# A change to a kernel

A Trainium2 kernel in Tile for eight cores. Each change is traced through the code before it is run; then its result is given, and at the end why.

## The inputs

From the reference program:

~~~python
kernel_name = 'mk_early_fusion_d1_tok_img768_r4_aaea8b'
~~~

The reference program's inputs, by name, type and shape, before any split over the cores:

~~~text
x: bfloat16 [8, 3, 96, 96]
txt: bfloat16 [8, 128, 192]
L0_tok_proj_w: bfloat16 [192, 768]
L0_tok_proj_b: bfloat16 [192]
L0_tok_pos_embed: bfloat16 [1, 36, 192]
L0_attn_e: bfloat16 [2, 512, 192]
L0_attn_p: bfloat16 [2, 512, 192]
L0_attn_ln_w: bfloat16 [192]
L0_attn_W_qk: bfloat16 [12, 192]
L0_attn_W_o: bfloat16 [192, 2304]
L0_attn_wte: bfloat16 [50257, 192]
L0_ffn_ln_w: bfloat16 [192]
L0_ffn_w_router: bfloat16 [192, 16]
L0_ffn_wi: bfloat16 [16, 192, 768]
L0_ffn_wo: bfloat16 [16, 768, 192]
~~~

## The kernel

This version passes the check below.

~~~python
import math
import concourse.bass as bass
from concourse import mybir
C8 = ("core_a", "core_b", "hbm")
BF = mybir.dt.bfloat16
F16 = mybir.dt.float16
F32 = mybir.dt.float32
ALU = mybir.AluOpType
ACTF = mybir.ActivationFunctionType
AX = mybir.AxisListType.X
E = 192
H = 12
NEXP = 16
V = 50257
NW = 9408
G8 = [list(range(8))]
EPS1, EPS2 = 1e-5, 1e-6
def input_shard_spec():
    return {
        "x": (C8, None, None, None),
        "txt": (C8, None, None),
        "L0_attn_W_o": (None, C8),
        "L0_attn_wte": (None, C8),
        "L0_ffn_wi": (C8, None, None),
        "L0_ffn_wo": (C8, None, None),
    }
def kernel(tc, ins, outs):
    nc = tc.nc
    out = outs[0]
    V_, A_, P_, T_, S_ = nc.vector, nc.scalar, nc.gpsimd, nc.tensor, nc.sync
    with tc.sbuf_pool(name="sb", bufs=1) as sb, tc.psum_pool(name="pw_", bufs=3) as pw_, tc.psum_pool(name="ps_", bufs=3) as ps_, tc.psum_pool(name="pa_", bufs=2) as pa_:
        def st(shape, dt, name):
            return sb.tile(shape, dt, name=name)
        def ps(shape, dt, name, tag="w"):
            return {"w": pw_, "s": ps_, "a": pa_}[tag].tile(shape, dt, name=name, tag=tag)
        xs = st([48, 6, 96], BF, "xs")
        H_b = st([128, E], BF, "hb")
        rows = st([14, E], BF, "rows")
        pw = st([96, 2, 768], BF, "pw")
        wo_n = st([96, 2, 288], BF, "wo_n")
        pos = st([36, E], BF, "pos")
        pb = st([1, E], BF, "pb")
        rt = st([96, 2, NEXP], BF, "rt")
        lnf_row = st([128, E], BF, "lnf_row")
        S_.dma_start(out=H_b[:], in_=ins["txt"][0])
        A_.dma_start(out=rows[0:12, :], in_=ins["L0_attn_W_qk"][:, :])
        for c in range(3):
            (S_, A_, S_)[c].dma_start(out=xs[16 * c : 16 * c + 16], in_=ins["x"][0, c].rearrange("(h q) w -> q h w", q=16))
        A_.dma_start(out=rows[12:13, :], in_=ins["L0_attn_ln_w"][:].unsqueeze(0))
        S_.dma_start(out=pw[:], in_=ins["L0_tok_proj_w"][:].rearrange("(j p) d -> p j d", p=96))
        A_.dma_start(out=wo_n[:], in_=ins["L0_attn_W_o"][:].rearrange("(j p) d -> p j d", p=96))
        A_.preload_act_table_set("natural_log_exp_and_others")
        S_.dma_start(out=rows[13:14, :], in_=ins["L0_ffn_ln_w"][:].unsqueeze(0))
        S_.dma_start(out=pos[:], in_=ins["L0_tok_pos_embed"][0])
        S_.dma_start(out=pb[:], in_=ins["L0_tok_proj_b"][:].unsqueeze(0))
        wte = ins["L0_attn_wte"][:].rearrange("r c -> (r c)")
        wt = st([128, NW], BF, "wt")
        wtv = wte[0 : 128 * NW].rearrange("(p f) -> p f", p=128)
        NWC = [0, 2400, 4800, 7200, NW]
        for i in range(4):
            S_.dma_start(out=wt[:, NWC[i] : NWC[i + 1]], in_=wtv[:, NWC[i] : NWC[i + 1]])
        wt2 = st([81, 24], BF, "wt2")
        S_.dma_start(out=wt2[:], in_=wte[128 * NW : V * 24].rearrange("(p f) -> p f", p=81))
        S_.dma_start(out=rt[:], in_=ins["L0_ffn_w_router"][:].rearrange("(k p) e -> p k e", p=96))
        wi = st([96, 2, 2, 768], BF, "wi")
        S_.dma_start(out=wi[:], in_=ins["L0_ffn_wi"][:].rearrange("e (k p) f -> p e k f", p=96))
        wo = st([128, 2, 6, E], BF, "wo")
        S_.dma_start(out=wo[:], in_=ins["L0_ffn_wo"][:].rearrange("e (f p) d -> p e f d", p=128))
        S_.dma_start(out=lnf_row[:], in_=ins["L0_ffn_ln_w"][:].partition_broadcast(128))
        ones = st([128, 128], BF, "ones")
        V_.memset(ones[:], 1.0)
        ident = st([128, 128], BF, "ident")
        P_.affine_select(ident[:], ones[:], pattern=[[-1, 128]], compare_op=ALU.is_equal, fill=0.0, base=0, channel_multiplier=1)
        epsc = st([128, 3], F32, "epsc")
        for i, v in enumerate((1e-10 / (1 + EPS1), 1e-5, 1e-11 / (1 + EPS2))):
            V_.memset(epsc[:, i : i + 1], v)
        zeros = st([128, 128], BF, "zeros")
        V_.memset(zeros[:], 0.0)
        mask = st([128, 128], BF, "mask")
        P_.affine_select(mask[:], zeros[:], pattern=[[-1, 128]], compare_op=ALU.is_ge, fill=-1e30, base=0, channel_multiplier=1)
        nreg = st([128, 2], F32, "nreg")
        P_.iota(nreg[:], pattern=[[36, 2]], base=1, channel_multiplier=1, allow_small_or_imprecise_dtypes=True)
        rps = ps([96, 2, 14], BF, "rps")
        for k in range(2):
            T_.transpose(rps[:, k, :], rows[:, k * 96 : k * 96 + 96], ident[0:14, 0:14])
        cols = st([96, 2, 14], F32, "cols")
        V_.tensor_copy(cols[:], rps[:])
        w2 = st([96, 2, H], F32, "w2")
        V_.tensor_mul(w2[:], cols[:, :, 0:H], cols[:, :, 12:13].to_broadcast([96, 2, H]))
        A_.activation(w2[:], w2[:], ACTF.Square, scale=float((1.0 / math.sqrt(E)) ** 0.5 * (1 + EPS1) ** -0.5))
        lnAs = st([96, 2], F32, "lnAs")
        V_.tensor_scalar(lnAs[:], cols[:, :, 12], float((1 + EPS1) ** -0.5), None, ALU.mult)
        xhT = st([96, 2, 164], BF, "xhT")
        vT = st([96, 2, 164], BF, "vT")
        qw = st([96, 2, H, 164], BF, "qw")
        def stats(src, n, dst, name):
            s6 = st([128, 6], F32, "s6" + name)
            V_.bn_stats(s6[0:n], src)
            V_.bn_aggr(dst, s6[0:n])
        def layernorm1(c, n, src):
            mv = st([128, 2], F32, f"mv{c}")
            stats(src, n, mv[0:n], f"a{c}")
            rs = st([128, 1], F32, f"rs{c}")
            A_.activation(rs[0:n], mv[0:n, 1:2], ACTF.Ln, bias=epsc[0:n, 0:1])
            A_.activation(rs[0:n], rs[0:n], ACTF.Exp, scale=-0.5)
            xh = st([128, E], BF, f"xh{c}")
            V_.tensor_scalar(xh[0:n], src, mv[0:n, 0:1], rs[0:n], ALU.subtract, ALU.mult)
            xtp = ps([96, 2, 128], BF, "xtp")
            lo, hi = (36, 164) if c else (0, 36)
            for k in range(2):
                T_.transpose(xtp[:, k, 0:n], xh[0:n, k * 96 : k * 96 + 96], ident[0:n, 0:n])
            V_.tensor_copy(xhT[:, :, lo:hi], xtp[:, :, 0:n])
            for k in range(2):
                A_.mul(vT[:, k, lo:hi], xtp[:, k, 0:n], lnAs[:, k : k + 1])
        def make_qw(lo, hi, hs):
            nh = hs.stop - hs.start
            V_.tensor_tensor(
                qw[:, :, hs, lo:hi],
                xhT[:, :, lo:hi].unsqueeze(2).to_broadcast([96, 2, nh, hi - lo]),
                w2[:, :, hs].unsqueeze(3).to_broadcast([96, 2, nh, hi - lo]),
                ALU.mult,
            )
        xp = st([48, 576], BF, "xp")
        xpv = xp[:].rearrange("p (w h v) -> p w h v", w=16, h=6)
        V_.tensor_copy(xpv[:, 0:10], xs[:].rearrange("p h (v w) -> p w h v", w=16)[:, 0:10])
        P_.tensor_copy(xpv[:, 10:16], xs[:].rearrange("p h (v w) -> p w h v", w=16)[:, 10:16])
        layernorm1(1, 128, H_b[:])
        xT = st([96, 2, 4, 36], BF, "xT")
        xps = ps([96, 2, 4, 3, 12], F32, "xps")
        for hf in range(2):
            for th in range(3):
                T_.matmul(xps[:, hf, :, th, :].rearrange("p f c -> p c f"), xp[:, th * 192 + hf * 96 : th * 192 + hf * 96 + 96], ident[0:48, 0:48], start=True, stop=True)
        for hf in range(2):
            (V_.tensor_copy if hf else A_.copy)(
                xT[:, hf].rearrange("p d (c r) -> p d c r", r=3),
                xps[:, hf].rearrange("p f t c -> p (f t) c").rearrange("p (r d) c -> p d c r", d=4),
            )
        wop = ps([96, 3, E], BF, "wop")
        for m in range(3):
            for j in range(2):
                T_.transpose(wop[:, m, j * 96 : j * 96 + 96], wo_n[:, j, m * 96 : m * 96 + 96], ident[0:96, 0:96])
        wol = st([96, 3 * E], BF, "wol")
        A_.copy(wol[:], wop[:].rearrange("p m d -> p (m d)"))
        woT = st([96, 8, 3 * E], BF, "woT")
        with tc.collective(replica_groups=G8, shared_outs=[woT[:]], sems=1) as cc:
            (recv,) = cc.sems
            inc = cc.remote_dma_broadcast_einops(woT[:], wol[:], remote_sem=recv, repeat="R p f -> S p R f")
            cc.wait_inc(recv, inc, acquire=[woT[:]])
        woh = woT[:].rearrange("p r f -> p (r f)").rearrange("p (h k d) -> p h k d", h=H, k=2)
        projT = st([96, 8, E], BF, "projT")
        for g in range(2):
            pt = ps([96, 4, E], BF, "pt")
            for c in range(4):
                for j in range(2):
                    T_.transpose(pt[:, c, j * 96 : j * 96 + 96], pw[:, j, (4 * g + c) * 96 : (4 * g + c + 1) * 96], ident[0:96, 0:96])
            A_.copy(projT[:, 4 * g : 4 * g + 4, :], pt[:])
        hA = ps([36, E], F32, "hA", "a")
        T_.matmul(hA[:], ident[0:36, 0:36], pos[:], start=True, stop=False)
        T_.matmul(hA[:], ones[0:1, 0:36], pb[:], start=False, stop=False)
        for db in range(4):
            for hf in range(2):
                T_.matmul(hA[:], xT[:, hf, db, :], projT[:, db * 2 + hf, :], start=False, stop=(db == 3 and hf == 1))
        make_qw(36, 164, slice(0, 3))
        make_qw(36, 164, slice(3, 6))
        layernorm1(0, 36, hA[:])
        Hh = st([128, E], F32, "Hh")
        A_.copy(Hh[0:36, :], hA[:])
        make_qw(0, 36, slice(0, 6))
        make_qw(0, 36, slice(6, 12))
        make_qw(36, 164, slice(6, 9))
        make_qw(36, 164, slice(9, 12))
        PB = st([128, H, 164], BF, "PB")
        nm = st([128, H], F32, "nm")
        lB = st([128, H], F32, "lB")
        rB = st([128, H], F32, "rB")
        def scoresB(g):
            sB = ps([128, 3, 164], F32, "sB", "s")
            hs = slice(3 * g, 3 * g + 3)
            T_.matmul(sB[:, :, 36:164], ident[:], mask[:].unsqueeze(1).to_broadcast([128, 3, 128]), start=True, stop=False)
            for k in range(2):
                T_.matmul(sB[:, :, 36:164], xhT[:, k, 36:164], qw[:, k, hs, 36:164], start=False, stop=(k == 1))
            for k in range(2):
                T_.matmul(sB[:, :, 0:36], xhT[:, k, 36:164], qw[:, k, hs, 0:36], start=(k == 0), stop=(k == 1))
            V_.tensor_reduce(nm[:, hs], sB[:], axis=AX, op=ALU.max, negate=True)
            for i in range(3):
                h = 3 * g + i
                A_.activation(PB[:, h, :], sB[:, i, :], ACTF.Exp, bias=nm[:, h : h + 1], accum_out=lB[:, h : h + 1])
            V_.reciprocal(rB[:, hs], lB[:, hs])
            for i in range(3):
                h = 3 * g + i
                V_.tensor_scalar(PB[:, h, :], PB[:, h, :], rB[:, h : h + 1], None, ALU.mult)
        def scoresA():
            sA = ps([36, H, 36], F32, "sA")
            for k in range(2):
                T_.matmul(sA[:], xhT[:, k, 0:36], qw[:, k, :, 0:36], start=(k == 0), stop=False)
            T_.matmul(sA[:], ident[0:36, 0:36], mask[0:36, 0:36].unsqueeze(1).to_broadcast([36, H, 36]), start=False, stop=True)
            mA = st([36, H], F32, "mA")
            V_.tensor_reduce(mA[:], sA[:], axis=AX, op=ALU.max)
            tA = st([36, H, 36], F32, "tA")
            V_.tensor_tensor(tA[:], sA[:], mA[:].unsqueeze(2).to_broadcast([36, H, 36]), ALU.subtract)
            PA = st([36, H, 36], BF, "PA")
            A_.activation(PA[:], tA[:], ACTF.Exp)
            lA = st([36, H], F32, "lA")
            V_.tensor_reduce(lA[:], PA[:], axis=AX, op=ALU.add)
            V_.reciprocal(lA[:], lA[:])
            PAn = st([36, H, 36], BF, "PAn")
            P_.tensor_tensor(PAn[:], PA[:], lA[:].unsqueeze(2).to_broadcast([36, H, 36]), ALU.mult)
            return PAn
        U = [st([36, H, E], BF, "UA"), st([128, H, E], BF, "UB")]
        def makeU(c, g):
            n, lo, hi = ((36, 0, 36), (128, 36, 164))[c]
            up = ps([128, 2, E], F32, "up")
            for k in range(2):
                T_.matmul(up[0:n], vT[:, k, lo:hi], woh[:, 2 * g : 2 * g + 2, k, :], start=(k == 0), stop=(k == 1))
            if g % 2 or c == 0:
                V_.tensor_copy(U[c][:, 2 * g : 2 * g + 2, :], up[0:n])
            else:
                A_.copy(U[c][:, 2 * g : 2 * g + 2, :], up[0:n])
        wacc = ps([128, 20, 24], F32, "wacc", "a")
        def wte_sum(i0, i1):
            for i in range(i0, i1):
                a, b = i * 480, min(NW, i * 480 + 480)
                T_.matmul(wacc[:].rearrange("p a b -> p (a b)")[:, 0 : b - a], ones[:], wt[:, a:b], start=(i == 0), stop=False)
        scoresB(0)
        scoresB(1)
        PAn = scoresA()
        scoresB(2)
        for g in range(2):
            makeU(1, g)
        wte_sum(0, 5)
        scoresB(3)
        for g in range(2, 6):
            makeU(1, g)
        for g in range(6):
            makeU(0, g)
        wte_sum(5, 15)
        PTA = st([36, H, 164], BF, "PTA")
        PTB = st([128, H, 128], BF, "PTB")
        def transP(g):
            hs = slice(3 * g, 3 * g + 3)
            ptb = ps([128, 3, 128], BF, "ptb", "s")
            for i in range(3):
                T_.transpose(ptb[:, i, :], PB[:, 3 * g + i, 36:164], ident[:])
            pta = ps([36, 3, 164], BF, "pta", "s")
            for i in range(3):
                T_.transpose(pta[:, i, 36:164], PB[:, 3 * g + i, 0:36], ident[:])
            for i in range(3):
                T_.transpose(pta[:, i, 0:36], PAn[:, 3 * g + i, :], ident[0:36, 0:36])
            V_.tensor_copy(PTB[:, hs, :], ptb[:])
            A_.copy(PTA[:, hs, :], pta[:])
        aAB = ps([128, 2, E], F32, "aAB", "a")
        def attend(g):
            for h in range(3 * g, 3 * g + 3):
                T_.matmul(aAB[:, 1, :], PTB[:, h, :], U[1][:, h, :], start=(h == 0), stop=False)
            for h in range(3 * g, 3 * g + 3):
                T_.matmul(aAB[:, 1, :], PTA[:, h, 36:164], U[0][:, h, :], start=False, stop=False)
            for h in range(3 * g, 3 * g + 3):
                T_.matmul(aAB[0:36, 0, :], PTA[:, h, 0:36], U[0][:, h, :], start=False, stop=False)
        transP(0)
        transP(1)
        wte_sum(15, 20)
        T_.matmul(wacc[:, 0, :], ones[0:81, :], wt2[:], start=False, stop=True)
        av = st([128, 24], F32, "av")
        V_.tensor_reduce(av[:], wacc[:].rearrange("p a b -> p b a"), axis=AX, op=ALU.add)
        avb = st([128, 24], BF, "avb")
        V_.tensor_scalar(avb[:], av[:], -1.0 / V, None, ALU.mult)
        avg = st([128, 8, 24], BF, "avg")
        with tc.collective(replica_groups=G8, shared_outs=[avg[:]], sems=1) as cc:
            (recv,) = cc.sems
            inc = cc.remote_dma_broadcast_einops(avg[:], avb[:], remote_sem=recv, repeat="R p f -> S p R f")
            cc.wait_inc(recv, inc, acquire=[avg[:]])
        attend(0)
        transP(2)
        attend(1)
        transP(3)
        attend(2)
        attend(3)
        avp = ps([96, 2], F32, "avp")
        for k in range(2):
            T_.matmul(avp[:, k : k + 1], avg[0:1].rearrange("p r f -> p (r f)")[:, k * 96 : k * 96 + 96], ones[0:1, 0:1], start=True, stop=True)
        avc = st([96, 2], BF, "avc")
        V_.tensor_copy(avc[:], avp[:])
        crp = ps([1, 2, E], F32, "crp")
        for g in range(6):
            for k in range(2):
                T_.matmul(crp[:], avc[:, k : k + 1], woh[:, 2 * g : 2 * g + 2, k, :], start=(g == 0 and k == 0), stop=(g == 5 and k == 1))
        cr = st([1, 2, E], BF, "cr")
        V_.tensor_copy(cr[:], crp[:])
        for i in range(2):
            T_.matmul(aAB[0:36, 0, :], ones[0:1, 0:36], cr[:, i, :], start=False, stop=False)
        for i in range(2):
            T_.matmul(aAB[:, 1, :], ones[0:1, :], cr[:, i, :], start=False, stop=(i == 1))
        tri = st([128, 128], BF, "tri")
        P_.affine_select(tri[:], ones[:], pattern=[[1, 128]], compare_op=ALU.is_ge, fill=0.0, base=0, channel_multiplier=-1)
        iota = st([128, 1024], F16, "iota")
        P_.iota(iota[:], pattern=[[1, 1024]], base=0, channel_multiplier=0, allow_small_or_imprecise_dtypes=True)
        tab = st([1, 8, 2], F16, "tab")
        P_.iota(tab[:], pattern=[[64, 8], [512, 2]], base=-1, channel_multiplier=0, allow_small_or_imprecise_dtypes=True)
        thr = st([128, 2, 8, 2], F32, "thr")
        P_.iota(thr[:], pattern=[[0, 2], [64, 8], [512, 2]], base=64, channel_multiplier=0, allow_small_or_imprecise_dtypes=True)
        onesh = st([1, 128], F16, "onesh")
        P_.memset(onesh[:], 1.0)
        identh = st([128, 128], F16, "identh")
        P_.tensor_copy(identh[:], ident[:])
        jrow = st([1, 64], BF, "jrow")
        P_.iota(jrow[:].rearrange("o (a c) -> o a c", a=16), pattern=[[1, 16], [16, 4]], base=0, channel_multiplier=0, allow_small_or_imprecise_dtypes=True)
        iR = st([64, 16], F32, "iR")
        P_.iota(iR[:], pattern=[[64, 16]], base=0, channel_multiplier=0, allow_small_or_imprecise_dtypes=True)
        sel = st([128, 2, 2, 82], BF, "sel")
        P_.memset(sel[:], 1.0)
        for c, off in ((0, 0), (1, 36)):
            P_.affine_select(sel[:, c], sel[:, c], pattern=[[-1, 2], [-2, 82]], compare_op=ALU.is_equal, fill=0.0, base=off, channel_multiplier=1)
        mv = st([128, 2, 2], F32, "mvb")
        P_.memset(mv[:], 1.0)
        hc = st([128, 2, E], BF, "hc")
        P_.memset(hc[:, 0, :], 0.0)
        V_.reciprocal(nreg[:], nreg[:])
        jps = ps([64, 1], F32, "jps")
        T_.matmul(jps[:], jrow[:], ones[0:1, 0:1], start=True, stop=True)
        jv = st([64, 16], F32, "jv")
        V_.tensor_scalar(jv[:], iR[:], jps[:, 0:1], None, ALU.add)
        lnF = [cols[:, k, 13:14] for k in range(2)]
        rts = st([96, 2, NEXP], BF, "rts")
        for k in range(2):
            V_.tensor_scalar(rts[:, k, :], rt[:, k, :], lnF[k], None, ALU.mult)
        lnFs = st([96, 2], F32, "lnFs")
        V_.tensor_scalar(lnFs[:], cols[:, :, 13], float((1 + EPS2) ** -0.5), None, ALU.mult)
        V_.tensor_scalar(lnf_row[:], lnf_row[:], float((1 + EPS2) ** -0.5), None, ALU.mult)
        h2 = st([128, 2, E], F32, "h2")
        for c, n, src in ((1, 128, H_b[:]), (0, 36, Hh[0:36, :])):
            V_.scalar_tensor_tensor(h2[0:n, c, :], aAB[0:n, c, :], nreg[0:n, c : c + 1], src, ALU.mult, ALU.add)
            stats(h2[0:n, c, :], n, mv[0:n, c, :], f"b{c}")
            V_.tensor_scalar(hc[0:n, c, :], h2[0:n, c, :], mv[0:n, c, 0:1], None, ALU.subtract)
        rr = st([128, 2, 2], F32, "rr")
        for i in range(2):
            A_.activation(rr[:, i, :], mv[:, :, 1], ACTF.Ln, bias=epsc[:, i + 1 : i + 2])
        A_.activation(rr[:], rr[:], ACTF.Exp, scale=-0.5)
        nzp = ps([96, 2, 256], BF, "nzp")
        nzT = st([96, 2, 256], BF, "nzT")
        for k in range(2):
            for c in (1, 0):
                T_.transpose(nzp[:, k, c * 128 : c * 128 + 128], hc[:, c, k * 96 : k * 96 + 96], ident[:])
            (V_.tensor_copy, A_.copy)[k](nzT[:, k, :], nzp[:, k, :])
        lg = ps([128, 2, NEXP], F32, "lg")
        for c in range(2):
            for k in range(2):
                T_.matmul(lg[:, c, :], nzT[:, k, c * 128 : c * 128 + 128], rts[:, k, :], start=(k == 0), stop=(k == 1))
        mx = st([128, 2], F32, "mx")
        V_.tensor_reduce(mx[:], lg[:], axis=AX, op=ALU.max)
        mxb = mx[:].unsqueeze(2).to_broadcast([128, 2, NEXP])
        oh = st([128, 2, NEXP], BF, "oh")
        V_.tensor_tensor(oh[:], lg[:], mxb, ALU.is_equal)
        prp = ps([128, 2, NEXP], F32, "prp")
        tabr = tab[:].rearrange("o a b -> o (a b)")
        T_.matmul(prp[:], onesh[:], tabr.unsqueeze(1).to_broadcast([1, 2, NEXP]), start=True, stop=False)
        T_.matmul(prp[:, 0, :], tri[0:36, :], oh[0:36, 0, :], start=False, stop=False)
        T_.matmul(prp[:, 1, :], ones[0:36, :], oh[0:36, 0, :], start=False, stop=False)
        T_.matmul(prp[:, 1, :], tri[:], oh[:, 1, :], start=False, stop=True)
        g_ = st([128, 2, NEXP], F32, "g_")
        V_.tensor_tensor(g_[:], prp[:], thr[:].rearrange("p c a b -> p c (a b)"), ALU.is_ge)
        V_.scalar_tensor_tensor(g_[:], g_[:], 4096.0, prp[:], ALU.mult, ALU.add)
        V_.tensor_tensor(g_[:], g_[:], oh[:], ALU.mult)
        slot = st([128, 2], F32, "slot")
        V_.tensor_reduce(slot[:], g_[:], axis=AX, op=ALU.add)
        D = [st([36, 1024], BF, "DA"), st([128, 1024], BF, "DB")]
        xd = st([96, 2, 8, 2, 64], BF, "xd")
        xr = st([96, 2, 8, 2, 64], BF, "xr")
        for e in range(2):
            for c, n in ((1, 128), (0, 36)):
                V_.tensor_scalar(D[c][:, e * 512 : e * 512 + 512], iota[0:n, e * 512 : e * 512 + 512], slot[0:n, c : c + 1], rr[0:n, 1, c : c + 1], ALU.is_equal, ALU.mult)
            for k in range(2):
                xdp = ps([96, 8, 64], F32, "xdp", "s")
                T_.matmul(xdp[:], hc[:, 1, k * 96 : k * 96 + 96], D[1][:, e * 512 : e * 512 + 512], start=True, stop=False)
                T_.matmul(xdp[:], hc[0:36, 0, k * 96 : k * 96 + 96], D[0][:, e * 512 : e * 512 + 512], start=False, stop=True)
                if k:
                    A_.mul(xd[:, e, :, k, :], xdp[:], lnFs[:, k : k + 1])
                else:
                    V_.tensor_scalar(xd[:, e, :, k, :], xdp[:], lnFs[:, k : k + 1], None, ALU.mult)
            with tc.collective(replica_groups=G8, shared_outs=[xr[:, e]], sems=1) as cc:
                (recv,) = cc.sems
                inc = cc.remote_dma_broadcast_einops(
                    xr[:, e].rearrange("p r k j -> p r (k j)"), xd[:, e].rearrange("p r k j -> p r (k j)"), remote_sem=recv, rearrange="R p S f -> S p R f"
                )
                cc.wait_inc(recv, inc, acquire=[xr[:, e]])
        ls = st([128, 2, NEXP], F32, "ls")
        V_.tensor_tensor(ls[:], lg[:], mxb, ALU.subtract)
        p = st([128, 2], F32, "p")
        for c in range(2):
            A_.activation(ls[:, c, :], ls[:, c, :], ACTF.Exp, scale=rr[:, 1, c : c + 1], accum_out=p[:, c : c + 1])
        V_.reciprocal(p[:], p[:])
        slh = st([128, 2], F16, "slh")
        V_.tensor_copy(slh[:], slot[:])
        ph = st([128, 2], F16, "ph")
        V_.tensor_copy(ph[:], p[:])
        slp = ps([64, 2, 164], F32, "slp")
        for i, row in ((0, slh), (1, ph)):
            for c, n, lo, hi in ((0, 36, 0, 36), (1, 128, 36, 164)):
                T_.matmul(slp[:, i, lo:hi], row[0:n, c : c + 1].to_broadcast([n, 64]), identh[0:n, 0:n], start=True, stop=True)
        sls = st([64, 2, 164], F16, "sls")
        V_.tensor_copy(sls[:], slp[:])
        DT = st([64, 16, 164], BF, "DT")
        for r in range(16):
            V_.scalar_tensor_tensor(DT[:, r, :], sls[:, 0, :], jv[:, r : r + 1], sls[:, 1, :], ALU.is_equal, ALU.mult)
        pu = st([128, 2], F32, "pu")
        V_.scalar_tensor_tensor(pu[:], slot[:], 2048.0, p[:], ALU.is_gt, ALU.mult)
        V_.tensor_mul(pu[:], pu[:], rr[:, 1, :])
        base = st([128, 2, 2, E], BF, "base")
        for c, n in ((0, 36), (1, 128)):
            u = st([128, E], F32, f"u{c}")
            P_.tensor_mul(u[0:n], hc[0:n, c, :], lnf_row[0:n])
            V_.scalar_tensor_tensor(u[0:n], u[0:n], pu[0:n, c : c + 1], h2[0:n, c, :], ALU.mult, ALU.add)
            zz = st([128, E], F32, f"zz{c}")
            V_.tensor_scalar(zz[0:n], h2[0:n, c, :], mv[0:n, c, 0:1], rr[0:n, 0, c : c + 1], ALU.subtract, ALU.mult)
            P_.tensor_add(u[0:n], u[0:n], zz[0:n])
            P_.tensor_copy(base[0:n, c, 0, :], u[0:n])
            P_.tensor_sub(base[0:n, c, 1, :], u[0:n], base[0:n, c, 0, :])
        cp = ps([82, 2, E], F32, "cp", "a")
        hT = st([128, 2, 6, 4, 8, 16], BF, "hT")
        rsend = st([128, 2, 4, E], BF, "rsend")
        ret = st([64, 2, 8, E], BF, "ret")
        for e in range(2):
            for f in range(6):
                hp = ps([128, 8, 64], F32, "hp", "s")
                for k in range(2):
                    T_.matmul(hp[:], wi[:, e, k, f * 128 : f * 128 + 128], xr[:, e, :, k, :], start=(k == 0), stop=(k == 1))
                o = hT[:, e, f].rearrange("p q b c -> p b q c")
                i_ = hp[:].rearrange("p b (q c) -> p b q c", q=4)
                if f % 2:
                    V_.tensor_scalar(o, i_, 0.0, None, ALU.max)
                else:
                    A_.activation(o, i_, ACTF.Relu)
            for q in range(4):
                yp = ps([128, E], F32, "yp")
                for f in range(6):
                    T_.matmul(yp[:], hT[:, e, f, q], wo[:, e, f, :], start=(f == 0), stop=(f == 5))
                if q % 2:
                    V_.tensor_copy(rsend[:, e, q, :], yp[:])
                else:
                    A_.copy(rsend[:, e, q, :], yp[:])
            with tc.collective(replica_groups=G8, shared_outs=[ret[:, e]], sems=1) as cc:
                (recv,) = cc.sems
                inc = cc.remote_dma_broadcast_einops(
                    ret[:, e], rsend[:, e], remote_sem=recv, rearrange="R (S a) b c -> S (a b) R c"
                )
                cc.wait_inc(recv, inc, acquire=[ret[:, e]])
        for par in range(2):
            i = 0
            for lh in range(2):
                for c, n in ((0, 36), (1, 128)):
                    T_.matmul(cp[:, par, :], sel[0:n, c, par, :], base[0:n, c, lh, :], start=(i == 0 and par == 0), stop=False)
                    i += 1
        dtv = DT[:].rearrange("p r (i c) -> p r c i", c=2)
        for e in range(2):
            for par in range(2):
                for r in range(8):
                    T_.matmul(cp[:, par, :], DT[:, 8 * e + r, par : 164 : 2], ret[:, e, r, :], start=False, stop=(e == 1 and r == 7 and par == 1))
        fin = st([82, 2, E], BF, "fin")
        A_.copy(fin[:, 0, :], cp[:, 0, :])
        V_.tensor_copy(fin[:, 1, :], cp[:, 1, :])
        gF = st([82, 8, 2 * E], BF, "gF")
        with tc.collective(replica_groups=G8, shared_outs=[gF[:]], sems=1) as cc:
            (recv,) = cc.sems
            inc = cc.remote_dma_broadcast_einops(gF[:], fin[:].rearrange("p c d -> p (c d)"), remote_sem=recv, repeat="R p f -> S p R f")
            cc.wait_inc(recv, inc, acquire=[gF[:]])
        ov = out.rearrange("b (i c) e -> i b (c e)", c=2)
        S_.dma_start(out=ov[:, 0:4], in_=gF[:, 0:4])
        A_.dma_start(out=ov[:, 4:8], in_=gF[:, 4:8])
~~~

## The check

Each version is built for the chip and then run in the instruction-level simulator with its race detector on. The run must end, and the outputs must be finite and agree with the reference within bounds. A version can fail by a data race, a semaphore race, a deadlock, NaN or inf, wrong values, a read of memory that it has not written, or a refusal by the build. The simulator fills memory that was never written with NaN and refuses most reads of bytes that still belong to an earlier tile. Tile gives a tile its slot at its first write; tiles of one tag take their slots in the order in which the code first writes them, while other ready work may be reordered; a deadlock over slots is found when the kernel is built.

## Change 1, to the kernel above

~~~diff
--- before.py
+++ after.py
@@ -29,44 +29,44 @@
     out = outs[0]
     V_, A_, P_, T_, S_ = nc.vector, nc.scalar, nc.gpsimd, nc.tensor, nc.sync
     with tc.sbuf_pool(name="sb", bufs=1) as sb, tc.psum_pool(name="pw_", bufs=3) as pw_, tc.psum_pool(name="ps_", bufs=3) as ps_, tc.psum_pool(name="pa_", bufs=2) as pa_:
+        ms = tc.manual_schedule(engines={mybir.EngineType.PE, mybir.EngineType.Pool})
+        ms.__enter__()
         def st(shape, dt, name):
             return sb.tile(shape, dt, name=name)
         def ps(shape, dt, name, tag="w"):
             return {"w": pw_, "s": ps_, "a": pa_}[tag].tile(shape, dt, name=name, tag=tag)
+        def warm(n):
+            junk = ps([128, 480], F32, "junk", "s")
+            for i in range(n):
+                T_.matmul(junk[:], ones[:], wt[:, i * 480 : i * 480 + 480], start=True, stop=True)
         xs = st([48, 6, 96], BF, "xs")
         H_b = st([128, E], BF, "hb")
-        rows = st([14, E], BF, "rows")
+        rows = st([13, E], BF, "rows")
+        rows_f = st([1, E], BF, "rows_f")
         pw = st([96, 2, 768], BF, "pw")
         wo_n = st([96, 2, 288], BF, "wo_n")
         pos = st([36, E], BF, "pos")
         pb = st([1, E], BF, "pb")
         rt = st([96, 2, NEXP], BF, "rt")
         lnf_row = st([128, E], BF, "lnf_row")
-        S_.dma_start(out=H_b[:], in_=ins["txt"][0])
-        A_.dma_start(out=rows[0:12, :], in_=ins["L0_attn_W_qk"][:, :])
-        for c in range(3):
-            (S_, A_, S_)[c].dma_start(out=xs[16 * c : 16 * c + 16], in_=ins["x"][0, c].rearrange("(h q) w -> q h w", q=16))
-        A_.dma_start(out=rows[12:13, :], in_=ins["L0_attn_ln_w"][:].unsqueeze(0))
-        S_.dma_start(out=pw[:], in_=ins["L0_tok_proj_w"][:].rearrange("(j p) d -> p j d", p=96))
-        A_.dma_start(out=wo_n[:], in_=ins["L0_attn_W_o"][:].rearrange("(j p) d -> p j d", p=96))
-        A_.preload_act_table_set("natural_log_exp_and_others")
-        S_.dma_start(out=rows[13:14, :], in_=ins["L0_ffn_ln_w"][:].unsqueeze(0))
-        S_.dma_start(out=pos[:], in_=ins["L0_tok_pos_embed"][0])
-        S_.dma_start(out=pb[:], in_=ins["L0_tok_proj_b"][:].unsqueeze(0))
+        def xload(q, c):
+            q.dma_start(out=xs[16 * c : 16 * c + 16], in_=ins["x"][0, c].rearrange("(h q) w -> q h w", q=16))
         wte = ins["L0_attn_wte"][:].rearrange("r c -> (r c)")
         wt = st([128, NW], BF, "wt")
         wtv = wte[0 : 128 * NW].rearrange("(p f) -> p f", p=128)
         NWC = [0, 2400, 4800, 7200, NW]
-        for i in range(4):
-            S_.dma_start(out=wt[:, NWC[i] : NWC[i + 1]], in_=wtv[:, NWC[i] : NWC[i + 1]])
-        wt2 = st([81, 24], BF, "wt2")
-        S_.dma_start(out=wt2[:], in_=wte[128 * NW : V * 24].rearrange("(p f) -> p f", p=81))
-        S_.dma_start(out=rt[:], in_=ins["L0_ffn_w_router"][:].rearrange("(k p) e -> p k e", p=96))
-        wi = st([96, 2, 2, 768], BF, "wi")
-        S_.dma_start(out=wi[:], in_=ins["L0_ffn_wi"][:].rearrange("e (k p) f -> p e k f", p=96))
-        wo = st([128, 2, 6, E], BF, "wo")
-        S_.dma_start(out=wo[:], in_=ins["L0_ffn_wo"][:].rearrange("e (f p) d -> p e f d", p=128))
-        S_.dma_start(out=lnf_row[:], in_=ins["L0_ffn_ln_w"][:].partition_broadcast(128))
+        def wload(i):
+            return S_.dma_start(out=wt[:, NWC[i] : NWC[i + 1]], in_=wtv[:, NWC[i] : NWC[i + 1]])
+        xload(S_, 0)
+        xload(A_, 1)
+        xload(S_, 2)
+        P_.dma_start(out=rows[0:12, :], in_=ins["L0_attn_W_qk"][:, :])
+        A_.dma_start(out=pw[:], in_=ins["L0_tok_proj_w"][:].rearrange("(j p) d -> p j d", p=96))
+        S_.dma_start(out=H_b[:], in_=ins["txt"][0])
+        A_.preload_act_table_set("natural_log_exp_and_others")
+        P_.dma_start(out=rows[12:13, :], in_=ins["L0_attn_ln_w"][:].unsqueeze(0))
+        S_.dma_start(out=wo_n[:], in_=ins["L0_attn_W_o"][:].rearrange("(j p) d -> p j d", p=96))
+        wload(0)
         ones = st([128, 128], BF, "ones")
         V_.memset(ones[:], 1.0)
         ident = st([128, 128], BF, "ident")
@@ -80,16 +80,22 @@
         P_.affine_select(mask[:], zeros[:], pattern=[[-1, 128]], compare_op=ALU.is_ge, fill=-1e30, base=0, channel_multiplier=1)
         nreg = st([128, 2], F32, "nreg")
         P_.iota(nreg[:], pattern=[[36, 2]], base=1, channel_multiplier=1, allow_small_or_imprecise_dtypes=True)
-        rps = ps([96, 2, 14], BF, "rps")
-        for k in range(2):
-            T_.transpose(rps[:, k, :], rows[:, k * 96 : k * 96 + 96], ident[0:14, 0:14])
-        cols = st([96, 2, 14], F32, "cols")
-        V_.tensor_copy(cols[:], rps[:])
+        P_.dma_start(out=pos[:], in_=ins["L0_tok_pos_embed"][0])
+        P_.dma_start(out=pb[:], in_=ins["L0_tok_proj_b"][:].unsqueeze(0))
+        P_.dma_start(out=rows_f[:], in_=ins["L0_ffn_ln_w"][:].unsqueeze(0))
+        P_.dma_start(out=rt[:], in_=ins["L0_ffn_w_router"][:].rearrange("(k p) e -> p k e", p=96))
+        P_.dma_start(out=lnf_row[:], in_=ins["L0_ffn_ln_w"][:].partition_broadcast(128))
+        cols = st([96, 2, 13], F32, "cols")
         w2 = st([96, 2, H], F32, "w2")
-        V_.tensor_mul(w2[:], cols[:, :, 0:H], cols[:, :, 12:13].to_broadcast([96, 2, H]))
-        A_.activation(w2[:], w2[:], ACTF.Square, scale=float((1.0 / math.sqrt(E)) ** 0.5 * (1 + EPS1) ** -0.5))
         lnAs = st([96, 2], F32, "lnAs")
-        V_.tensor_scalar(lnAs[:], cols[:, :, 12], float((1 + EPS1) ** -0.5), None, ALU.mult)
+        def small_rows():
+            rps = ps([96, 2, 14], BF, "rps")
+            for k in range(2):
+                T_.transpose(rps[:, k, 0:13], rows[:, k * 96 : k * 96 + 96], ident[0:13, 0:13])
+            V_.tensor_copy(cols[:], rps[:, :, 0:13])
+            V_.tensor_mul(w2[:], cols[:, :, 0:H], cols[:, :, 12:13].to_broadcast([96, 2, H]))
+            A_.activation(w2[:], w2[:], ACTF.Square, scale=float((1.0 / math.sqrt(E)) ** 0.5 * (1 + EPS1) ** -0.5))
+            V_.tensor_scalar(lnAs[:], cols[:, :, 12], float((1 + EPS1) ** -0.5), None, ALU.mult)
         xhT = st([96, 2, 164], BF, "xhT")
         vT = st([96, 2, 164], BF, "vT")
         qw = st([96, 2, H, 164], BF, "qw")
@@ -110,6 +116,9 @@
             for k in range(2):
                 T_.transpose(xtp[:, k, 0:n], xh[0:n, k * 96 : k * 96 + 96], ident[0:n, 0:n])
             V_.tensor_copy(xhT[:, :, lo:hi], xtp[:, :, 0:n])
+            return xtp
+        def make_vT(c, n, xtp):
+            lo, hi = (36, 164) if c else (0, 36)
             for k in range(2):
                 A_.mul(vT[:, k, lo:hi], xtp[:, k, 0:n], lnAs[:, k : k + 1])
         def make_qw(lo, hi, hs):
@@ -124,7 +133,6 @@
         xpv = xp[:].rearrange("p (w h v) -> p w h v", w=16, h=6)
         V_.tensor_copy(xpv[:, 0:10], xs[:].rearrange("p h (v w) -> p w h v", w=16)[:, 0:10])
         P_.tensor_copy(xpv[:, 10:16], xs[:].rearrange("p h (v w) -> p w h v", w=16)[:, 10:16])
-        layernorm1(1, 128, H_b[:])
         xT = st([96, 2, 4, 36], BF, "xT")
         xps = ps([96, 2, 4, 3, 12], F32, "xps")
         for hf in range(2):
@@ -135,17 +143,30 @@
                 xT[:, hf].rearrange("p d (c r) -> p d c r", r=3),
                 xps[:, hf].rearrange("p f t c -> p (f t) c").rearrange("p (r d) c -> p d c r", d=4),
             )
+        xtpB = layernorm1(1, 128, H_b[:])
+        small_rows()
+        make_vT(1, 128, xtpB)
         wop = ps([96, 3, E], BF, "wop")
         for m in range(3):
             for j in range(2):
                 T_.transpose(wop[:, m, j * 96 : j * 96 + 96], wo_n[:, j, m * 96 : m * 96 + 96], ident[0:96, 0:96])
         wol = st([96, 3 * E], BF, "wol")
-        A_.copy(wol[:], wop[:].rearrange("p m d -> p (m d)"))
+        A_.copy(wol[:, 0:288], wop[:].rearrange("p m d -> p (m d)")[:, 0:288])
+        V_.tensor_copy(wol[:, 288:576], wop[:].rearrange("p m d -> p (m d)")[:, 288:576])
+        A_.copy(wt[0:1, NWC[1] : NWC[1] + 1], wol[0:1, 0:1])
         woT = st([96, 8, 3 * E], BF, "woT")
         with tc.collective(replica_groups=G8, shared_outs=[woT[:]], sems=1) as cc:
             (recv,) = cc.sems
             inc = cc.remote_dma_broadcast_einops(woT[:], wol[:], remote_sem=recv, repeat="R p f -> S p R f")
             cc.wait_inc(recv, inc, acquire=[woT[:]])
+        for i in range(1, 4):
+            wload(i)
+        wt2 = st([81, 24], BF, "wt2")
+        S_.dma_start(out=wt2[:], in_=wte[128 * NW : V * 24].rearrange("(p f) -> p f", p=81))
+        wi = st([96, 2, 2, 768], BF, "wi")
+        S_.dma_start(out=wi[:], in_=ins["L0_ffn_wi"][:].rearrange("e (k p) f -> p e k f", p=96))
+        wo = st([128, 2, 6, E], BF, "wo")
+        S_.dma_start(out=wo[:], in_=ins["L0_ffn_wo"][:].rearrange("e (p f) d -> p e f d", p=128))
         woh = woT[:].rearrange("p r f -> p (r f)").rearrange("p (h k d) -> p h k d", h=H, k=2)
         projT = st([96, 8, E], BF, "projT")
         for g in range(2):
@@ -162,23 +183,21 @@
                 T_.matmul(hA[:], xT[:, hf, db, :], projT[:, db * 2 + hf, :], start=False, stop=(db == 3 and hf == 1))
         make_qw(36, 164, slice(0, 3))
         make_qw(36, 164, slice(3, 6))
-        layernorm1(0, 36, hA[:])
         Hh = st([128, E], F32, "Hh")
-        A_.copy(Hh[0:36, :], hA[:])
-        make_qw(0, 36, slice(0, 6))
-        make_qw(0, 36, slice(6, 12))
-        make_qw(36, 164, slice(6, 9))
-        make_qw(36, 164, slice(9, 12))
         PB = st([128, H, 164], BF, "PB")
         nm = st([128, H], F32, "nm")
         lB = st([128, H], F32, "lB")
         rB = st([128, H], F32, "rB")
+        sBs = {}
         def scoresB(g):
-            sB = ps([128, 3, 164], F32, "sB", "s")
+            sB = sBs[g] = ps([128, 3, 164], F32, "sB", "s")
             hs = slice(3 * g, 3 * g + 3)
             T_.matmul(sB[:, :, 36:164], ident[:], mask[:].unsqueeze(1).to_broadcast([128, 3, 128]), start=True, stop=False)
             for k in range(2):
                 T_.matmul(sB[:, :, 36:164], xhT[:, k, 36:164], qw[:, k, hs, 36:164], start=False, stop=(k == 1))
+        def scoresBA(g):
+            sB = sBs[g]
+            hs = slice(3 * g, 3 * g + 3)
             for k in range(2):
                 T_.matmul(sB[:, :, 0:36], xhT[:, k, 36:164], qw[:, k, hs, 0:36], start=(k == 0), stop=(k == 1))
             V_.tensor_reduce(nm[:, hs], sB[:], axis=AX, op=ALU.max, negate=True)
@@ -212,10 +231,7 @@
             up = ps([128, 2, E], F32, "up")
             for k in range(2):
                 T_.matmul(up[0:n], vT[:, k, lo:hi], woh[:, 2 * g : 2 * g + 2, k, :], start=(k == 0), stop=(k == 1))
-            if g % 2 or c == 0:
-                V_.tensor_copy(U[c][:, 2 * g : 2 * g + 2, :], up[0:n])
-            else:
-                A_.copy(U[c][:, 2 * g : 2 * g + 2, :], up[0:n])
+            (V_.tensor_copy, A_.copy)[g % 2](U[c][:, 2 * g : 2 * g + 2, :], up[0:n])
         wacc = ps([128, 20, 24], F32, "wacc", "a")
         def wte_sum(i0, i1):
             for i in range(i0, i1):
@@ -223,17 +239,25 @@
                 T_.matmul(wacc[:].rearrange("p a b -> p (a b)")[:, 0 : b - a], ones[:], wt[:, a:b], start=(i == 0), stop=False)
         scoresB(0)
         scoresB(1)
+        make_vT(0, 36, layernorm1(0, 36, hA[:]))
+        A_.copy(Hh[0:36, :], hA[:])
+        make_qw(0, 36, slice(0, 6))
+        make_qw(0, 36, slice(6, 12))
+        make_qw(36, 164, slice(6, 9))
+        make_qw(36, 164, slice(9, 12))
+        scoresBA(0)
+        scoresBA(1)
+        scoresB(2)
+        scoresBA(2)
         PAn = scoresA()
-        scoresB(2)
-        for g in range(2):
+        wte_sum(0, 5)
+        for g in range(3):
             makeU(1, g)
-        wte_sum(0, 5)
         scoresB(3)
-        for g in range(2, 6):
+        scoresBA(3)
+        for g in range(3, 6):
             makeU(1, g)
-        for g in range(6):
-            makeU(0, g)
-        wte_sum(5, 15)
+        wte_sum(5, 10)
         PTA = st([36, H, 164], BF, "PTA")
         PTB = st([128, H, 128], BF, "PTB")
         def transP(g):
@@ -256,40 +280,14 @@
                 T_.matmul(aAB[:, 1, :], PTA[:, h, 36:164], U[0][:, h, :], start=False, stop=False)
             for h in range(3 * g, 3 * g + 3):
                 T_.matmul(aAB[0:36, 0, :], PTA[:, h, 0:36], U[0][:, h, :], start=False, stop=False)
+        for g in range(3):
+            makeU(0, g)
         transP(0)
+        for g in range(3, 6):
+            makeU(0, g)
         transP(1)
-        wte_sum(15, 20)
+        wte_sum(10, 20)
         T_.matmul(wacc[:, 0, :], ones[0:81, :], wt2[:], start=False, stop=True)
-        av = st([128, 24], F32, "av")
-        V_.tensor_reduce(av[:], wacc[:].rearrange("p a b -> p b a"), axis=AX, op=ALU.add)
-        avb = st([128, 24], BF, "avb")
-        V_.tensor_scalar(avb[:], av[:], -1.0 / V, None, ALU.mult)
-        avg = st([128, 8, 24], BF, "avg")
-        with tc.collective(replica_groups=G8, shared_outs=[avg[:]], sems=1) as cc:
-            (recv,) = cc.sems
-            inc = cc.remote_dma_broadcast_einops(avg[:], avb[:], remote_sem=recv, repeat="R p f -> S p R f")
-            cc.wait_inc(recv, inc, acquire=[avg[:]])
-        attend(0)
-        transP(2)
-        attend(1)
-        transP(3)
-        attend(2)
-        attend(3)
-        avp = ps([96, 2], F32, "avp")
-        for k in range(2):
-            T_.matmul(avp[:, k : k + 1], avg[0:1].rearrange("p r f -> p (r f)")[:, k * 96 : k * 96 + 96], ones[0:1, 0:1], start=True, stop=True)
-        avc = st([96, 2], BF, "avc")
-        V_.tensor_copy(avc[:], avp[:])
-        crp = ps([1, 2, E], F32, "crp")
-        for g in range(6):
-            for k in range(2):
-                T_.matmul(crp[:], avc[:, k : k + 1], woh[:, 2 * g : 2 * g + 2, k, :], start=(g == 0 and k == 0), stop=(g == 5 and k == 1))
-        cr = st([1, 2, E], BF, "cr")
-        V_.tensor_copy(cr[:], crp[:])
-        for i in range(2):
-            T_.matmul(aAB[0:36, 0, :], ones[0:1, 0:36], cr[:, i, :], start=False, stop=False)
-        for i in range(2):
-            T_.matmul(aAB[:, 1, :], ones[0:1, :], cr[:, i, :], start=False, stop=(i == 1))
         tri = st([128, 128], BF, "tri")
         P_.affine_select(tri[:], ones[:], pattern=[[1, 128]], compare_op=ALU.is_ge, fill=0.0, base=0, channel_multiplier=-1)
         iota = st([128, 1024], F16, "iota")
@@ -319,18 +317,54 @@
         T_.matmul(jps[:], jrow[:], ones[0:1, 0:1], start=True, stop=True)
         jv = st([64, 16], F32, "jv")
         V_.tensor_scalar(jv[:], iR[:], jps[:, 0:1], None, ALU.add)
-        lnF = [cols[:, k, 13:14] for k in range(2)]
+        lfp = ps([96, 2], F32, "lfp")
+        for k in range(2):
+            T_.matmul(lfp[:, k : k + 1], rows_f[:, k * 96 : k * 96 + 96], ones[0:1, 0:1], start=True, stop=True)
+        lnF_ = st([96, 2], F32, "lnF")
+        V_.tensor_copy(lnF_[:], lfp[:])
+        lnF = [lnF_[:, k : k + 1] for k in range(2)]
         rts = st([96, 2, NEXP], BF, "rts")
         for k in range(2):
             V_.tensor_scalar(rts[:, k, :], rt[:, k, :], lnF[k], None, ALU.mult)
         lnFs = st([96, 2], F32, "lnFs")
-        V_.tensor_scalar(lnFs[:], cols[:, :, 13], float((1 + EPS2) ** -0.5), None, ALU.mult)
+        V_.tensor_scalar(lnFs[:], lnF_[:], float((1 + EPS2) ** -0.5), None, ALU.mult)
         V_.tensor_scalar(lnf_row[:], lnf_row[:], float((1 + EPS2) ** -0.5), None, ALU.mult)
+        av = st([128, 24], F32, "av")
+        V_.tensor_reduce(av[:], wacc[:].rearrange("p a b -> p b a"), axis=AX, op=ALU.add)
+        avb = st([128, 24], BF, "avb")
+        V_.tensor_scalar(avb[:], av[:], -1.0 / V, None, ALU.mult)
+        avg = st([128, 8, 24], BF, "avg")
+        with tc.collective(replica_groups=G8, shared_outs=[avg[:]], sems=1) as cc:
+            (recv,) = cc.sems
+            inc = cc.remote_dma_broadcast_einops(avg[:], avb[:], remote_sem=recv, repeat="R p f -> S p R f")
+            cc.wait_inc(recv, inc, acquire=[avg[:]])
+        attend(0)
+        transP(2)
+        attend(1)
+        transP(3)
+        attend(2)
+        avp = ps([96, 2], F32, "avp")
+        for k in range(2):
+            T_.matmul(avp[:, k : k + 1], avg[0:1].rearrange("p r f -> p (r f)")[:, k * 96 : k * 96 + 96], ones[0:1, 0:1], start=True, stop=True)
+        avc = st([96, 2], BF, "avc")
+        V_.tensor_copy(avc[:], avp[:])
+        crp = ps([1, 2, E], F32, "crp")
+        for g in range(6):
+            for k in range(2):
+                T_.matmul(crp[:], avc[:, k : k + 1], woh[:, 2 * g : 2 * g + 2, k, :], start=(g == 0 and k == 0), stop=(g == 5 and k == 1))
+        cr = st([1, 2, E], BF, "cr")
+        V_.tensor_copy(cr[:], crp[:])
+        attend(3)
+        for i in range(2):
+            T_.matmul(aAB[0:36, 0, :], ones[0:1, 0:36], cr[:, i, :], start=False, stop=False)
+        for i in range(2):
+            T_.matmul(aAB[:, 1, :], ones[0:1, :], cr[:, i, :], start=False, stop=(i == 1))
         h2 = st([128, 2, E], F32, "h2")
         for c, n, src in ((1, 128, H_b[:]), (0, 36, Hh[0:36, :])):
             V_.scalar_tensor_tensor(h2[0:n, c, :], aAB[0:n, c, :], nreg[0:n, c : c + 1], src, ALU.mult, ALU.add)
             stats(h2[0:n, c, :], n, mv[0:n, c, :], f"b{c}")
             V_.tensor_scalar(hc[0:n, c, :], h2[0:n, c, :], mv[0:n, c, 0:1], None, ALU.subtract)
+        warm(7)
         rr = st([128, 2, 2], F32, "rr")
         for i in range(2):
             A_.activation(rr[:, i, :], mv[:, :, 1], ACTF.Ln, bias=epsc[:, i + 1 : i + 2])
@@ -341,21 +375,32 @@
             for c in (1, 0):
                 T_.transpose(nzp[:, k, c * 128 : c * 128 + 128], hc[:, c, k * 96 : k * 96 + 96], ident[:])
             (V_.tensor_copy, A_.copy)[k](nzT[:, k, :], nzp[:, k, :])
+        warm(1)
         lg = ps([128, 2, NEXP], F32, "lg")
         for c in range(2):
             for k in range(2):
                 T_.matmul(lg[:, c, :], nzT[:, k, c * 128 : c * 128 + 128], rts[:, k, :], start=(k == 0), stop=(k == 1))
+        warm(1)
         mx = st([128, 2], F32, "mx")
         V_.tensor_reduce(mx[:], lg[:], axis=AX, op=ALU.max)
         mxb = mx[:].unsqueeze(2).to_broadcast([128, 2, NEXP])
         oh = st([128, 2, NEXP], BF, "oh")
         V_.tensor_tensor(oh[:], lg[:], mxb, ALU.is_equal)
+        ls = st([128, 2, NEXP], F32, "ls")
+        V_.tensor_tensor(ls[:], lg[:], mxb, ALU.subtract)
+        p = st([128, 2], F32, "p")
+        for c in range(2):
+            A_.activation(ls[:, c, :], ls[:, c, :], ACTF.Exp, scale=rr[:, 1, c : c + 1], accum_out=p[:, c : c + 1])
+        V_.reciprocal(p[:], p[:])
+        sc = st([128, 2], F32, "sc")
+        V_.tensor_mul(sc[:], p[:], rr[:, 1, :])
         prp = ps([128, 2, NEXP], F32, "prp")
         tabr = tab[:].rearrange("o a b -> o (a b)")
         T_.matmul(prp[:], onesh[:], tabr.unsqueeze(1).to_broadcast([1, 2, NEXP]), start=True, stop=False)
         T_.matmul(prp[:, 0, :], tri[0:36, :], oh[0:36, 0, :], start=False, stop=False)
         T_.matmul(prp[:, 1, :], ones[0:36, :], oh[0:36, 0, :], start=False, stop=False)
         T_.matmul(prp[:, 1, :], tri[:], oh[:, 1, :], start=False, stop=True)
+        warm(3)
         g_ = st([128, 2, NEXP], F32, "g_")
         V_.tensor_tensor(g_[:], prp[:], thr[:].rearrange("p c a b -> p c (a b)"), ALU.is_ge)
         V_.scalar_tensor_tensor(g_[:], g_[:], 4096.0, prp[:], ALU.mult, ALU.add)
@@ -367,7 +412,7 @@
         xr = st([96, 2, 8, 2, 64], BF, "xr")
         for e in range(2):
             for c, n in ((1, 128), (0, 36)):
-                V_.tensor_scalar(D[c][:, e * 512 : e * 512 + 512], iota[0:n, e * 512 : e * 512 + 512], slot[0:n, c : c + 1], rr[0:n, 1, c : c + 1], ALU.is_equal, ALU.mult)
+                V_.tensor_scalar(D[c][:, e * 512 : e * 512 + 512], iota[0:n, e * 512 : e * 512 + 512], slot[0:n, c : c + 1], sc[0:n, c : c + 1], ALU.is_equal, ALU.mult)
             for k in range(2):
                 xdp = ps([96, 8, 64], F32, "xdp", "s")
                 T_.matmul(xdp[:], hc[:, 1, k * 96 : k * 96 + 96], D[1][:, e * 512 : e * 512 + 512], start=True, stop=False)
@@ -382,28 +427,19 @@
                     xr[:, e].rearrange("p r k j -> p r (k j)"), xd[:, e].rearrange("p r k j -> p r (k j)"), remote_sem=recv, rearrange="R p S f -> S p R f"
                 )
                 cc.wait_inc(recv, inc, acquire=[xr[:, e]])
-        ls = st([128, 2, NEXP], F32, "ls")
-        V_.tensor_tensor(ls[:], lg[:], mxb, ALU.subtract)
-        p = st([128, 2], F32, "p")
-        for c in range(2):
-            A_.activation(ls[:, c, :], ls[:, c, :], ACTF.Exp, scale=rr[:, 1, c : c + 1], accum_out=p[:, c : c + 1])
-        V_.reciprocal(p[:], p[:])
+        warm(5)
         slh = st([128, 2], F16, "slh")
         V_.tensor_copy(slh[:], slot[:])
-        ph = st([128, 2], F16, "ph")
-        V_.tensor_copy(ph[:], p[:])
-        slp = ps([64, 2, 164], F32, "slp")
-        for i, row in ((0, slh), (1, ph)):
-            for c, n, lo, hi in ((0, 36, 0, 36), (1, 128, 36, 164)):
-                T_.matmul(slp[:, i, lo:hi], row[0:n, c : c + 1].to_broadcast([n, 64]), identh[0:n, 0:n], start=True, stop=True)
-        sls = st([64, 2, 164], F16, "sls")
+        slp = ps([64, 164], F32, "slp")
+        for c, n, lo, hi in ((0, 36, 0, 36), (1, 128, 36, 164)):
+            T_.matmul(slp[:, lo:hi], slh[0:n, c : c + 1].to_broadcast([n, 64]), identh[0:n, 0:n], start=True, stop=True)
+        sls = st([64, 164], F16, "sls")
         V_.tensor_copy(sls[:], slp[:])
         DT = st([64, 16, 164], BF, "DT")
         for r in range(16):
-            V_.scalar_tensor_tensor(DT[:, r, :], sls[:, 0, :], jv[:, r : r + 1], sls[:, 1, :], ALU.is_equal, ALU.mult)
+            V_.tensor_scalar(DT[:, r, :], sls[:], jv[:, r : r + 1], None, ALU.is_equal)
         pu = st([128, 2], F32, "pu")
-        V_.scalar_tensor_tensor(pu[:], slot[:], 2048.0, p[:], ALU.is_gt, ALU.mult)
-        V_.tensor_mul(pu[:], pu[:], rr[:, 1, :])
+        V_.scalar_tensor_tensor(pu[:], slot[:], 2048.0, sc[:], ALU.is_gt, ALU.mult)
         base = st([128, 2, 2, E], BF, "base")
         for c, n in ((0, 36), (1, 128)):
             u = st([128, E], F32, f"u{c}")
@@ -422,7 +458,7 @@
             for f in range(6):
                 hp = ps([128, 8, 64], F32, "hp", "s")
                 for k in range(2):
-                    T_.matmul(hp[:], wi[:, e, k, f * 128 : f * 128 + 128], xr[:, e, :, k, :], start=(k == 0), stop=(k == 1))
+                    T_.matmul(hp[:], wi[:, e, k, f:768:6], xr[:, e, :, k, :], start=(k == 0), stop=(k == 1))
                 o = hT[:, e, f].rearrange("p q b c -> p b q c")
                 i_ = hp[:].rearrange("p b (q c) -> p b q c", q=4)
                 if f % 2:
@@ -465,3 +501,4 @@
         ov = out.rearrange("b (i c) e -> i b (c e)", c=2)
         S_.dma_start(out=ov[:, 0:4], in_=gF[:, 0:4])
         A_.dma_start(out=ov[:, 4:8], in_=gF[:, 4:8])
+        ms.__exit__(None, None, None)
~~~

### Trace

1. Hunks in order.
   - A manual schedule for PE and Pool opens and closes around the body. `warm(n)` adds `junk` tiles on tag "s".
   - `rows` shrinks to 13 rows plus a separate `rows_f`. Loads move between the SP, ACT and Pool queues.
   - `cols` has 13 columns. The rows work moves into `small_rows`.
   - `layernorm1` returns `xtp`, and `make_vT` is split off.
   - xps comes before layernorm 1. The `wol` copy is split over ACT and DVE, a one-element copy goes into `wt`, and the late loads (`wload(1..3)`, `wt2`, `wi`, `wo`) follow the first collective.
   - `wo` is laid out "(p f)". `scoresB` is split in two. The U and wte order changes.
   - The avg collective moves behind the constants. `lfp` is new. `attend(3)` moves behind `crp`.
   - `sc` = p·rr is used in D and pu. DT becomes a pure one-hot. `wi` is sliced `f:768:6`.

2. Could fixed PE order make a "w" slot (3 bufs) wait on later PE work?
   - First writes run xps, xtpB, rps, wop, pt, pt, xtp0, sA, up...
   - wop takes xps's slot, whose readers are the two xT copies, written earlier and fed by earlier matmuls.
   - At worst pt0 waits for xtpB's slot. That is freed by `make_vT(1, 128, xtpB)`, which needs lnAs from `small_rows()`, and the rps transposes come before it on PE.
   - Counting likewise, pt1 needs at worst the tiles up to rps released, xtp0 those up to wop, sA those up to pt0, up(1,0) those up to pt1, and up(1,1) those up to xtp0. The last is freed by `make_vT(0, 36, ...)`, emitted before `scoresBA(0)`.
   - In the tail the order is jps, lfp, avp, crp, nzp, lg, prp, slp, yp. prp needs crp's slot, read by the `cr` copy. slp needs nzp's, read by the nzT copies. The first yp needs lg's, whose readers `mx`, `oh` and `ls` all precede it. Every release depends only on earlier PE instructions.

3. The same question for "s" (3) and "a" (2).
   - sB0, sB1 and sB2 fill the three "s" slots. sB3 needs sB0, whose max and exps follow `scoresBA(0)`, before `scoresB(3)`. Then ptb0 takes sB1, pta0 takes sB2, ptb1 takes sB3 and pta1 takes ptb0 after its PTB copy.
   - junk is never read, so its slot frees after its own matmuls. The next PE writer follows in PE order, and TensorE matmuls complete in program order.
   - "a" runs hA, wacc, aAB, cp. aAB needs hA, last read by the Hh copy. cp needs wacc, read by `av`. No cycle appears.

4. Does splitting `scoresB` harm an accumulation?
   - sB is 3·164·4 = 1968 B, one bank. The mask matmul has start=True on columns 36:164, and two k matmuls add to it.
   - The later `start=(k == 0)` on 0:36 clears bits bank-wide, but no further add reaches 36:164, and the Trainium skill's PSUM page says that only bits are cleared, not data.
   - Work in between uses other tiles, so other banks. `sBs[g]` returns the same tile, and the max is read after the last matmul.

5. `rps[:, k, 0:13]` is an odd bf16 transpose. Paired two-byte writes zero the half-word after the last element, so element 13 of each row is touched. The tile keeps width 14, so k=1 starts at byte 28, a multiple of 4, and the padding lies inside the tile. `V_.tensor_copy(cols[:], rps[:, :, 0:13])` never reads it. All 13 rows are filled by the 0:12 and 12:13 DMAs.

6. Does anything still read column 13 of `cols`? Both users now take `lnF_`. `lfp` comes from `rows_f[:, k * 96 : k * 96 + 96]` [1,96] against a [1,1] one, giving [96,1]. The second start=True leaves the first column's data. rows_f, rt and lnf_row are loaded on Pool's queue well before use, and their source and tile dtypes are those that the SP queue copied earlier, so no new cast arises.

7. ACT copies wop columns 0:288 and DVE 288:576. wop is 1152 B, one bank, and two engines reading one bank at once would collide. Tile's same-bank tracking orders a pair of engines within one tensor, as for the xT copies and the two `fin` copies. The halves cover all 576 columns.

8. `A_.copy(wt[0:1, NWC[1] : NWC[1] + 1], ...)` writes element 2400 of partition 0. `wload(1)` overwrites 2400:4800 afterwards, a tracked write-after-write, so the junk element is replaced before `wte_sum(5, 10)` reads 2400:4800. `wte_sum(0, 5)` reads 0:2400, covered by `wload(0)`. Chunk 19 has 288 columns, ending at 9408. `wt2` still joins last. warm(7) reads up to 3360, loaded by then.

9. The FFN hidden permutation: for f=0 the slice takes 0,6,...,762; for f=3, 3,...,765; for f=5, 5,...,767. Each has 128 elements. Partition p of hT[:, e, f] is hidden unit 6p+f, and `wo` with "(p f)" puts row 6p+f at partition p, index f. The sum is the same.

10. Is the gate still applied once?
    - D now holds one-hot·rr·p. With p = 1/sum of exps > 0, relu(p·x) = p·relu(x), and the second product is linear.
    - DT drops p and is exactly 0 or 1. pu = (slot>2048)·p·rr, as before. Dropped slots exceed 4096 and match neither iota nor jv.
    - `sc` is written before D, and ls, p and rr precede it. lg rows from 36 up for c=0 are finite, because hc is memset to 0, and the same rows of rr are finite, because mv is memset to 1.
    - `slp` [64,164] is fully covered by 0:36 and 36:164. jv is a [64,1] fp32 scalar per r, legal in the DVE `tensor_scalar`.

11. attend order: aAB's only start=True is h=0 in `attend(0)`, over all 128 partitions, so later start=False writes to [0:36, 0] first overwrite and then add. `attend(3)` after crp is still within the group, and the cr matmuls end it.

12. Pool's program order: ident waits only for a DVE memset. xp's second part waits for the xs loads. PAn waits for lA, whose PE inputs precede it. tri through the hc memset come next, then the avg exchange. The exchanges stand in the same order on every core, and none waits on a Pool instruction behind it. How the manual schedule is implemented, and which engine carries the exchange's wait, are not printed.

13. Weighing: no certain fault emerges. The riskiest accesses are the dummy write into `wt`, closed by the overlapping `wload(1)`, and the fixed PE slot order, closed by the readers in steps 2 and 3. The remaining doubt is the unseen behaviour of the manual schedule around collectives. The forecast is that the version will pass.

Verdict before the run: it passes the check (chance of passing: 85 in 100).

### Result

The version passed the check.

## Why change 1 passed

A near version read memory that it had not written, or went out of bounds:

~~~text
concourse.bass_interp.WorkerFailure: Worker process crashed during simulation: 1 (exit code 1), 2 (exit code 1), 3 (exit code 1), 4 (exit code 1), 5 (exit code 1), 6 (exit code 1), 7 (exit code 1), 8 (exit code 1)
Worker 1 raised RuntimeError: Attempt to read data for sbuf tensor lnAs_152 (id: 25) accessed memory that's uninitialized
(The other workers' errors are in this exception's `raised`, and on stderr.)
~~~

From that version to this one:

~~~diff
--- before.py
+++ after.py
@@ -117,4 +117,7 @@
                 T_.transpose(xtp[:, k, 0:n], xh[0:n, k * 96 : k * 96 + 96], ident[0:n, 0:n])
             V_.tensor_copy(xhT[:, :, lo:hi], xtp[:, :, 0:n])
+            return xtp
+        def make_vT(c, n, xtp):
+            lo, hi = (36, 164) if c else (0, 36)
             for k in range(2):
                 A_.mul(vT[:, k, lo:hi], xtp[:, k, 0:n], lnAs[:, k : k + 1])
@@ -141,6 +144,7 @@
                 xps[:, hf].rearrange("p f t c -> p (f t) c").rearrange("p (r d) c -> p d c r", d=4),
             )
-        layernorm1(1, 128, H_b[:])
+        xtpB = layernorm1(1, 128, H_b[:])
         small_rows()
+        make_vT(1, 128, xtpB)
         wop = ps([96, 3, E], BF, "wop")
         for m in range(3):
@@ -236,5 +240,5 @@
         scoresB(0)
         scoresB(1)
-        layernorm1(0, 36, hA[:])
+        make_vT(0, 36, layernorm1(0, 36, hA[:]))
         A_.copy(Hh[0:36, :], hA[:])
         make_qw(0, 36, slice(0, 6))
~~~

The place where the near version broke is the new position of the rows work. `lnAs` is now written only inside `small_rows()`, by `V_.tensor_scalar(lnAs[:], cols[:, :, 12], ...)`, and read by `A_.mul(vT[:, k, lo:hi], xtp[:, k, 0:n], lnAs[:, k : k + 1])`.

In the near version that `A_.mul` was still the end of `layernorm1`, and `layernorm1(1, 128, H_b[:])` stood above `small_rows()`. The read therefore preceded the tile's only write in the code. The message names the tile: "sbuf tensor lnAs_152 ... accessed memory that's uninitialized". It does not name the reader. The `A_.mul` is the only reader of `lnAs`.

This version moves the multiply into `make_vT` and calls `xtpB = layernorm1(1, 128, H_b[:])`, `small_rows()`, `make_vT(1, 128, xtpB)` in that order. The deciding rule comes from the code and the message: a read has to follow its writer in the emitted code, since dependencies are tracked from earlier accesses.

The kernel before the change had the same read inside `layernorm1`. There the straight-line `lnAs` write stood above the call. Holding `xtpB` longer is safe, because pt0, the third "w" tile after it, is first written later in the code, and that multiply, which runs on ACT, waits on no PE instruction from pt0 onward.

On a chip. No chip run of this version is shown, and a pass in the simulator leaves that open.

The trace in hindsight. The forecast was right, but the trace met the deciding order only in passing. Step 2 says `make_vT` "needs lnAs from `small_rows()`" while settling a slot question; no step checks the moved `lnAs` read against its writer as such, and step 13 names other accesses as riskiest. 

Recounted: sB 1968 B, wop 1152 B, `warm(7)` up to 3360, last `wt` chunk 288 columns, `f:768:6` 128 elements.

Step 12 left open which engine carries the exchange's wait. By default `cc.wait_inc` executes nothing and holds no engine; later accesses of the acquired buffers wait. The pass settles the manual schedule's fit around the collectives for the simulator only. Step 7 rests on Tile's same-bank tracking, which the pass agrees with.

To carry over. When straight-line setup is moved into a helper called later, find every reader of each tile it writes and check that the call precedes the reader, including reads hidden at the end of another helper.
